# Transformer block with style modulation, attention and top-2 mixture of eight experts

A Trainium2 kernel in raw Bass, and a series of changes to it. Each change is traced through the code, then its result is given.

The kernel runs 32 batches of 128 tokens through a software pipeline of slots, in which every engine walks the same slot numbers from -4 to 38 and works on a batch or pair at its own lag. SP loads inputs, masks and biases and stages the split queries and keys through `part_scr`; PE, ACT, DVE and Pool share the projections, the softmax, the norms and the routing. Pool then scatters each token's two rows to per-expert regions of `rows_scr`, and a second loop over 72 tiles fetches expert weights into `w_now`, runs the two-layer expert and scatters the gated rows to `y_scr`. Many buffers are rings of two or four entries indexed by `ring`, and hand-written semaphores, most with counts computed from the batch, pair or tile number, order the engines and DMAs. Constants are filled by Pool's `step`, which raises `const_ready` by one for each.

## The inputs

The reference program's inputs, by name, type and shape:

~~~text
x: float32 [32, 128, 128]
itok_B_34_63: int32 [32]
fside_Bx16xSxS_0: float32 [32, 16, 128, 128]
itok_B_6_14: int32 [32]
mask_Bx1xSxS_bk0: bool [32, 1, 128, 128]
L0_cond_W_ada: float32 [128, 256]
L0_cond_b_ada: float32 [256]
L0_cond_Wq: float32 [128, 128]
L0_cond_bq: float32 [128]
L0_cond_Wk: float32 [128, 128]
L0_cond_bk: float32 [128]
L0_cond_Wv: float32 [128, 128]
L0_cond_bv: float32 [128]
L0_cond_Wo: float32 [128, 128]
L0_cond_bo: float32 [128]
L0_cond_W1: float32 [128, 512]
L0_cond_b1: float32 [512]
L0_cond_W2: float32 [512, 128]
L0_cond_b2: float32 [128]
L0_cond_g2: float32 [128]
L0_cond_beta2: float32 [128]
L1_cond_ln_g: float32 [128]
L1_cond_ln_b: float32 [128]
L1_cond_subj_emb: float32 [32, 64]
L1_cond_hyp_w1: float32 [64, 128]
L1_cond_hyp_b1: float32 [128]
L1_cond_hyp_w2: float32 [128, 128]
L1_cond_hyp_b2: float32 [128]
L1_cond_sty_w1: float32 [128, 64]
L1_cond_sty_b1: float32 [64]
L1_cond_sty_w2: float32 [64, 256]
L1_cond_sty_b2: float32 [256]
L1_cond_router_w: float32 [128, 8]
L1_cond_exp_w1: float32 [8, 128, 512]
L1_cond_exp_b1: float32 [8, 512]
L1_cond_exp_w2: float32 [8, 512, 128]
L1_cond_exp_b2: float32 [8, 128]
~~~

## The kernel

This version passes the check below. Parts that the changes do not touch are left out, as marked.

~~~python
from contextlib import ExitStack
import numpy as np
import concourse.bass as bass
from concourse import mybir
ALU = mybir.AluOpType
ACT = mybir.ActivationFunctionType
AX = mybir.AxisListType
F32 = mybir.dt.float32
BF16 = mybir.dt.bfloat16
I32 = mybir.dt.int32
U32 = mybir.dt.uint32
U8 = mybir.dt.uint8
P = 128
NB = 32
H, HD = 16, 8
FF = 512
NCH = FF // P
E = 8
TOPK = 2
SLOTS = 8
Q_PART = [0, 0, 0, 1, 1, 1, 2, 2]
K_PART = [0, 1, 2, 0, 1, 2, 0, 1]
BK = 64 + NCH
VC = HD + 1
VW = 8 * VC
MASKED = -3.0e38
W_WIDTH = [2 * P, P, P, P, P, P, 64, 8]
W_AT = [sum(W_WIDTH[:k]) for k in range(len(W_WIDTH))]
W_COLS = sum(W_WIDTH)
ROW = 138
DEST, GATE = 136, 137
TOKENS = NB * P
REGION = TOKENS + P
MAX_TILES = TOPK * TOKENS // P + E - 1
TILES = -(-MAX_TILES // 4) * 4
NOWHERE = 4 * TOPK * TOKENS
EPS, EPS_T = 1e-5, 1e-8
# ... lines 38 to 40 left out
N_COLS = 15
class At:
    def __init__(self, unit, i, c, count=None):
        self.unit, self.i, self.c = unit, i, c
        self.count = count or (NB if unit == 4 else NB // 2)
    @property
    def v(self):
        return self.i * self.unit + self.c
    def ring(self, r):
        return self.c % r
    def turn(self, r):
        return self.i * (self.unit // r) + self.c // r
    def __bool__(self):
        return not isinstance(self.i, int) or 0 <= self.v < self.count
class Slot:
    def __init__(self, i, b):
        self.i, self.b, self.odd = i, b, b % 2 == 1
    def tile(self, lag):
        return At(4, self.i, self.b - lag, TILES)
    def batch(self, lag):
        return At(4, self.i, self.b - lag)
    def pair(self, ahead):
        return At(2, self.i, (self.b + ahead) // 2)
def wait(eng, sem, value):
    if not isinstance(value, int) or value > 0:
        eng.wait_ge(sem, value)
def wait_first(eng, *options):
    for exists, sem, value in options:
        if exists:
            wait(eng, sem, value)
            return
def settle(eng, n):
    if not isinstance(n.i, int):
        eng.nop(nofuse=True)
FIRST_SLOT, LOOP_FROM, LOOP_TO, LAST_SLOT = -4, 2, 6, 38
def all_slots(eng, slot, after=None):
    for s in range(FIRST_SLOT, 4 * LOOP_FROM):
        slot(Slot(s // 4, s % 4))
        if after and s in after:
            after[s]()
    with eng.Fori(LOOP_FROM, LOOP_TO) as i:
        for b in range(4):
            slot(Slot(i, b))
    for s in range(4 * LOOP_TO, LAST_SLOT + 1):
        slot(Slot(s // 4, s % 4))
def all_tiles(eng, slot):
    for s in range(0, 8):
        slot(Slot(s // 4, s % 4))
# ... lines 89 to 93 left out
def build(nc, a, out, phases=3):
    ctx = ExitStack()
    with ctx:
        def sb(name, shape, dt=F32):
            return ctx.enter_context(nc.sbuf_tensor(name, shape, dt))
        def sem(name):
            return ctx.enter_context(nc.semaphore(name))
        part_scr = nc.dram_tensor("part_scr", (2, 6, P, 2 * P), BF16, kind="Internal").ap()
        rows_scr = nc.dram_tensor("rows_scr", (E * REGION, ROW), F32, kind="Internal").ap()
        y_scr = nc.dram_tensor("y_scr", (TOPK * TOKENS + P, P), F32, kind="Internal").ap()
# ... lines 104 to 170 left out
        h_2 = sb("h_2", [P, P])
        up_t = sb("up_t", [P, NCH, P])
        act_1 = sb("act_1", [P, NCH, P])
        z_3 = sb("z_3", [P, P])
        h_t = sb("h_t", [P, 2, P])
        h_f = sb("h_f", [P, P])
        row = sb("row", [P, 2, TOPK, ROW])
        stat_f = sb("stat_f", [P, 2, 6])
        stat_2, stat_3, stat_t = (sb(n, [P, 6]) for n in ("stat_2", "stat_3", "stat_t"))
        mv_f = sb("mv_f", [P, 2, 2, 2])
        mv_2, mv_3, mv_t = (sb(n, [P, 2, 2]) for n in ("mv_2", "mv_3", "mv_t"))
        rs_f = sb("rs_f", [P, 2, 2])
        rs_2, rs_3, rs_t = (sb(n, [P, 2]) for n in ("rs_2", "rs_3", "rs_t"))
# ... lines 184 to 188 left out
        hot = sb("hot", [P, 2, TOPK, E])
        hot_b = sb("hot_b", [P, E], BF16)
        count = sb("count", [P, E])
        pos = sb("pos", [P, E])
        pick = sb("pick", [P, TOPK, E])
        slot_f = sb("slot_f", [P, TOPK])
        slot_i = sb("slot_i", [P, 2, TOPK], I32)
        def res(n):
            return resid[:, bass.ds(n.v, 1), :].rearrange("p o d -> p (o d)")
        def bank(name):
            return ctx.enter_context(nc.psum_tensor(name, [P, 512], F32))
        s_ps = [bank("s_ps0"), bank("s_ps1")]
        t_ps = [bank("t_ps0"), bank("t_ps1")]
# ... lines 202 to 220 left out
         v_hf, v_route, v_pos) = (
            sem(n) for n in ("v_statf", "v_xn", "v_xb", "v_v", "v_part", "v_s", "v_ctx", "v_x2", "v_n2",
                             "v_u", "v_gelu", "v_x3", "v_z", "v_statt", "v_hf", "v_route", "v_pos"))
        v_gates = sem("v_gates")
        v_mv, v_posc, v_hf3, v_rt = sem("v_mv"), sem("v_posc"), sem("v_hf3"), sem("v_rt")
        (g_rf, g_r2, g_r3, g_rt, g_sub, g_b2) = (sem(n) for n in ("g_rf", "g_r2", "g_r3", "g_rt", "g_sub", "g_b2"))
        g_rows = [sem(f"g_rows{r}") for r in range(2)]
        z_rows, z_rows_sp, z_rows_act, t_tab, mp_tab = sem("z_rows"), sem("z_rows_sp"), sem("z_rows_act"), sem("t_tab"), sem("mp_tab")
        b1_ready = sem("b1_ready")
        B1_STEPS = 14
        CONSTS = 27
        PADS_POOL, PADS_SP = 1, 4
        TAB_STEPS = 15
# ... lines 234 to 239 left out
        N_C, N_E, N_W = 3, 3 + E, 8
        PART = P * 2 * P
# ... lines 242 to 244 left out
        def _(sp):
            def load(dst, src, sem_):
                sp.dma_start(dst, src).then_inc(sem_, 16)
# ... lines 248 to 259 left out
            def load_x(j):
                wait(sp, v_xn, 2 * (j.v - 1))
                settle(sp, j)
                sp.dma_start(x_in[:, j.ring(2)], a["x"][bass.ds(j.v * 2, 2)].rearrange("b t d -> t b d")).then_inc(
                    x_loaded[j.ring(2)], 16)
            def load_mask(j):
                wait(sp, a_mask, j.v - 1)
                settle(sp, j)
                sp.dma_start(mask_u8[:, j.ring(2)], a["mask"][bass.ds(j.v * 2, 2)].rearrange("b q k -> q b k")).then_inc(
                    mask_loaded[j.ring(2)], 16)
            def load_bias(n):
                wait(sp, p_t, 4 * (n.v - 3))
                settle(sp, n)
                for h0 in (0, 8):
                    sp.dma_start(score[:, n.ring(4), h0:h0 + 8],
                                 a["bias"][bass.ds(n.v, 1), h0:h0 + 8].rearrange("o h q k -> q (o h) k")).then_inc(
                        bias_loaded[n.ring(4)], 16)
            def store_parts(j):
                if not isinstance(j.v, int) or j.v >= 2:
                    sp.wait_ge(stack_loaded[j.ring(2)], 16 * 12 * (j.turn(2)))
                settle(sp, j)
                sp.wait_ge(v_part, 4 * (j.v + 1))
                settle(sp, j)
                for half in range(2):
                    sp.dma_start(part_scr[j.ring(2), 3 * half:3 * half + 3].rearrange("a p t -> p a t"),
                                 qk_p[:, :, half, :]).then_inc(parts_stored, 16)
            def load_stack(j):
                r = j.ring(2)
                sp.wait_ge(parts_stored, 32 * (j.v + 1))
                settle(sp, j)
                wait(sp, p_s, 8 * (j.v - 1))
                settle(sp, j)
                base = r * 6 * PART
                for hh in range(2):
                    for s0, n_sl in ((0, 3), (3, 3), (6, 2)):
                        rows = slice(64 * hh + HD * s0, 64 * hh + HD * (s0 + n_sl))
                        q_src = bass.AP(tensor=part_scr.tensor, offset=base + Q_PART[s0] * PART + hh * 64 * 2 * P,
                                        ap=[[0, n_sl], [8 * 2 * P, HD], [1, 8 * 2 * P]])
                        k_src = bass.AP(tensor=part_scr.tensor, offset=base + 3 * PART + hh * 64 * 2 * P,
                                        ap=[[PART, n_sl], [8 * 2 * P, HD], [1, 8 * 2 * P]])
                        sp.dma_start(q_st[rows, r].rearrange("p a t -> p (a t)"), q_src).then_inc(stack_loaded[r], 16)
                        sp.dma_start(k_st[rows, r, hh].rearrange("p a t -> p (a t)"), k_src).then_inc(stack_loaded[r], 16)
            load_mask(At(2, 0, 0))
            load_bias(At(4, 0, 0))
            load_bias(At(4, 0, 1))
            def load_experts():
                sp.dma_start(w_e[:, :, X_W1:X_W2], a["exp_w1"].rearrange("e p n -> p e n")).then_inc(e_loaded, 16)
                for e in range(E):
                    sp.dma_start(w_e[:, e, X_W2:X_B1].rearrange("p (c n) -> p c n", c=NCH),
                                 a["exp_w2"][e].rearrange("(c p) n -> p c n", p=P)).then_inc(e_loaded, 16)
                sp.dma_start(w_e[:, :, X_B1:X_B2], a["exp_b1"]).then_inc(e_loaded, 16)
                sp.dma_start(w_e[:, :, X_B2:EXPERT],
                             a["exp_b2"].rearrange("(o e) n -> o e n", o=1).broadcast_to((P, E, P))).then_inc(e_loaded, 16)
            def slot(s):
# ... lines 314 to 316 left out
                    j = s.pair(8)
                    if not isinstance(j.v, int) or j.v >= 2:
                        load_x(j)
                if not s.odd:
                    if s.pair(2):
                        load_stack(s.pair(2))
                    if s.pair(2) and not (isinstance(s.i, int) and s.pair(2).v == 0):
                        load_mask(s.pair(2))
                if s.batch(-2) and not (isinstance(s.i, int) and s.batch(-2).v < 2):
                    load_bias(s.batch(-2))
                if s.odd and s.pair(3):
                    store_parts(s.pair(3))
            all_slots(sp, slot)
            sp.wait_ge(t_tab, 2)
            for e in range(PADS_SP, E):
                first = sp.value_load(pad_i[0:1, e:e + 1], min_val=0, max_val=E * REGION - P)
                sp.dma_start(rows_scr[bass.ds(first, P), :], zero_row[:, :]).then_inc(z_rows_sp, 16)
            for r in range(2):
                sp.wait_ge(g_rows[r], 32 * NB // 2)
            sp.wait_ge(z_rows, 16 * PADS_POOL)
            sp.wait_ge(z_rows_sp, 16 * (E - PADS_SP))
            sp.wait_ge(z_rows_act, 16 * (PADS_SP - PADS_POOL))
            sp.wait_ge(t_tab, TAB_STEPS)
            def load_rows(n):
                wait(sp, mp_t, n.v - 3)
                settle(sp, n)
                wait(sp, mv_meta, n.v - 3)
                settle(sp, n)
                first = sp.value_load(tab[0:1, 1, bass.ds(n.v, 1)], min_val=0, max_val=E * REGION - P)
                sp.dma_start(rows_in[:, n.ring(4)], rows_scr[bass.ds(first, P), :]).then_inc(rows_loaded[n.ring(4)], 16)
            load_rows(At(4, 0, 0, TILES))
            load_rows(At(4, 0, 1, TILES))
            def tile_slot(s):
                if s.tile(-2):
                    load_rows(s.tile(-2))
            all_tiles(sp, tile_slot)
            for r in range(4):
                sp.wait_ge(y_out[r], 16 * TILES // 4)
            for c in range(4):
                for k in range(TOPK):
# ... lines 357 to 365 left out
        def _(pool):
            def step(ins, n):
                ins.then_inc(const_ready, 1)
                pool.wait_ge(const_ready, n)
            step(nc.gpsimd.memset(ident[:], 0.0), 1)
            step(nc.gpsimd.affine_select(out=ident[:], in_=ident[:], compare_op=ALU.not_equal, fill=1.0, base=0,
# ... lines 372 to 384 left out
                                allow_small_or_imprecise_dtypes=True), 10)
            step(nc.gpsimd.iota(base_e[:], pattern=[[-(REGION // P), E]], base=0, channel_multiplier=0,
                                allow_small_or_imprecise_dtypes=True), 11)
            step(nc.gpsimd.memset(run[:], 0.0), 12)
            step(nc.gpsimd.memset(zero_row[:], 0.0), 13)
            step(nc.gpsimd.memset(zero_row[:, DEST:DEST + 1], float(NOWHERE)), 14)
            def sub(n, half):
                pool.wait_ge(v_s, 4 * n.v + 2 * half + 2)
                h0 = 8 * half
                sl = score[:, n.ring(4), h0:h0 + 8, :]
                nc.gpsimd.tensor_tensor(sl, sl, top[:, n.ring(2), h0:h0 + 8].unsqueeze(2).broadcast_to((P, 8, P)),
                                        ALU.subtract).then_inc(g_sub, 1)
            def slot(s):
# ... lines 398 to 404 left out
                if n:
                    wait(pool, v_x3, 4 * (n.v - 1) + 1)
                    nc.gpsimd.tensor_tensor(x_2b[:], res(n), b2_bc, ALU.add).then_inc(g_b2, 1)
                n = s.batch(4)
                if n:
# ... lines 410 to 413 left out
                if n:
                    pool.wait_ge(v_gates, 2 * n.v + 2)
                    pool.wait_ge(v_pos, 2 * n.v + 2)
                    settle(pool, n)
                    for k in range(TOPK):
                        nc.gpsimd.indirect_dma_start(
                            rows_scr[:, :], bass.IndirectOffsetOnAxis(ap=slot_i[:, n.ring(2), k:k + 1], axis=0),
                            row[:, n.ring(2), k, :], None).then_inc(g_rows[n.ring(2)], 16)
                if s.batch(0):
                    sub(s.batch(0), 0)
                n = s.batch(4)
                if n:
                    pool.wait_ge(v_statt, 3 * n.v + 3)
                    nc.gpsimd.tensor_tensor(rs_t[:, n.ring(2):n.ring(2) + 1], mv_t[:, n.ring(2), 1:2], m_half[:, 0:1],
# ... lines 428 to 448 left out
            for e in range(PADS_POOL):
                nc.gpsimd.indirect_dma_start(rows_scr[:, :], bass.IndirectOffsetOnAxis(ap=pad_i[:, e:e + 1], axis=0),
                                             zero_row[:, :], None).then_inc(z_rows, 16)
            def tile_slot(s):
                n = s.tile(3)
                if n:
                    pool.wait_ge(ma_y, n.v + 1)
                    settle(pool, n)
                    nc.gpsimd.indirect_dma_start(
                        y_scr[:, :], bass.IndirectOffsetOnAxis(ap=dest_i[:, n.ring(4):n.ring(4) + 1], axis=0),
                        y_g[:, n.ring(4)], None, bounds_check=TOPK * TOKENS - 1,
                        oob_is_err=False).then_inc(y_out[n.ring(4)], 16)
            all_tiles(pool, tile_slot)
        @block.scalar
        def _(act):
            def once(ins):
                ins.then_inc(pre_act, 1)
# ... lines 466 to 471 left out
            def style_1():
                act.wait_ge(pre_pe, 4)
                once(nc.scalar.activation(pre[:, 7], t_ps[0][:, 0:NB], ACT.Relu, bias=cols[:, C_HB1:C_HB1 + 1]))
            def style_2():
                act.wait_ge(pre_pe, 5)
                once(nc.scalar.activation(pre[:, 8], t_ps[1][:, 0:NB], ACT.Identity, bias=cols[:, C_HB2:C_HB2 + 1]))
            def style_3():
                act.wait_ge(pre_pe, 6)
                once(nc.scalar.activation(pre[0:64, 9], c_ps[0:64, 0:NB], ACT.Relu, bias=cols[0:64, C_SB1:C_SB1 + 1]))
            def style_4():
                act.wait_ge(pre_pe, 8)
                once(nc.scalar.activation(beta[:], t_ps[1][:, 0:NB], ACT.Identity, bias=cols[:, C_SB2B:C_SB2B + 1]))
            def style_5():
                act.wait_ge(style_dve, 4)
                once(nc.scalar.activation(pre[:, 10], pre[:, 1], ACT.Exp))
                act.wait_ge(pre_act, 8)
                once(nc.scalar.activation(pre[:, 11], pre[:, 10], ACT.Ln, bias=1.0))
            def exps(n, c):
                act.wait_ge(p_t, 4 * n.v + c + 1)
                wait(act, p_pv, 4 * n.v + c - 1)
                nc.scalar.activation(prob[:, c % 2], t_ps[c % 2][:, :], ACT.Exp).then_inc(a_exp, 1)
            def slot(s):
                n = s.batch(2)
                if n:
                    act.wait_ge(p_pv, 4 * n.v + 4)
                    wait(act, p_den, n.v)
                    nc.scalar.activation(ctx_u[:, :], c_ps[0:VW, 0:2 * P], ACT.Copy).then_inc(a_c, 1)
                n = s.batch(6)
                if n:
                    act.wait_ge(p_rr, n.v + 1)
                    wait(act, g_rows[n.ring(2)], 32 * n.turn(2))
                    nc.scalar.activation(row[:, n.ring(2), :, 0:P + E],
                                         m0[:, 0:P + E].unsqueeze(1).broadcast_to((P, TOPK, P + E)),
                                         ACT.Copy).then_inc(a_rr, 1)
                p = s.batch(1)
                if p:
                    exps(p, 0)
                if not s.odd and s.pair(4):
# ... lines 510 to 514 left out
                    for b in range(2):
                        nc.scalar.activation(x_t[:, j.ring(2), b * P:(b + 1) * P], m0[:, b * P:(b + 1) * P],
                                             ACT.Identity, bias=shift[:, bass.ds(j.v * 2 + b, 1)],
                                             scale=scale1[:, bass.ds(j.v * 2 + b, 1)]).then_inc(a_xt, 1)
                if s.odd and s.pair(3):
                    j = s.pair(3)
# ... lines 521 to 523 left out
                    nc.scalar.activation(qk_f[:, 0:2 * P], m0[:, 0:2 * P], ACT.Identity,
                                         bias=cols[:, C_BQ:C_BQ + 1], scale=float(HD) ** -0.5).then_inc(a_qk, 1)
                    nc.scalar.activation(qk_f[:, 2 * P:4 * P], m0[:, 2 * P:4 * P], ACT.Identity,
                                         bias=cols[:, C_BK:C_BK + 1]).then_inc(a_qk, 1)
# ... lines 528 to 563 left out
                if n:
                    act.wait_ge(v_route, 3 * n.v + 2)
                    nc.scalar.activation(gate[:, 1:2], gate[:, 0:1], ACT.Tanh, scale=0.5).then_inc(a_gate, 1)
                if s.odd and s.pair(1):
                    j = s.pair(1)
                    act.wait_ge(mask_loaded[j.ring(2)], 16 * (j.turn(2) + 1))
                    wait(act, p_s, 8 * (j.v - 1))
                    nc.scalar.activation(mask_b[:, j.ring(2)], mask_u8[:, j.ring(2)], ACT.Copy,
# ... lines 572 to 576 left out
            for e in range(PADS_POOL, PADS_SP):
                first = act.value_load(pad_i[0:1, e:e + 1], min_val=0, max_val=E * REGION - P)
                act.dma_start(rows_scr[bass.ds(first, P), :], zero_row[:, :]).then_inc(z_rows_act, 16)
            act.wait_ge(t_tab, TAB_STEPS)
            def tile_slot(s):
                n = s.tile(0)
                if n:
                    act.wait_ge(mp_t, n.v + 1)
                    wait(act, mp_up, n.v - 1)
                    nc.scalar.activation(h_mt[:, n.ring(2)], t_ps[n.ring(2)][:, 0:P], ACT.Copy).then_inc(ma_ht, 1)
                n = s.tile(1)
                if n:
                    act.wait_ge(mp_up, n.v + 1)
                    wait(act, mp_dn, n.v - 1)
                    for c in range(NCH):
                        ins = nc.scalar.activation(hid[:, n.ring(2), c], s_ps[n.ring(2)][:, c * P:(c + 1) * P], ACT.Relu,
                                                   bias=w_now[n.ring(4)][:, X_B1 + c:X_B1 + c + 1])
                    ins.then_inc(ma_relu, 1)
                n = s.tile(2)
                if n:
                    act.wait_ge(mv_y, n.v + 1)
                    wait(act, y_out[n.ring(4)], 16 * n.turn(4))
                    nc.scalar.activation(y_g[:, n.ring(4)], y_b[:, n.ring(2)], ACT.Copy,
                                         scale=gate_m[:, n.ring(4):n.ring(4) + 1]).then_inc(ma_y, 1)
            all_tiles(act, tile_slot)
        @block.vector
        def _(dve):
            seen = [0]
            def once(ins):
                ins.then_inc(pre_dve, 1)
                seen[0] += 1
                dve.wait_ge(pre_dve, seen[0])
            def stats_f(j, between=()):
                r = j.ring(2)
                dve.wait_ge(x_loaded[r], 16 * (j.turn(2) + 1))
                settle(dve, j)
                for b in range(2):
                    nc.vector.bn_stats(stat_f[:, b], x_in[:, r, b]).then_inc(v_statf, 1)
                dve.wait_ge(v_statf, 4 * j.v + 2)
                settle(dve, j)
                for b in range(2):
                    nc.vector.bn_aggr(mv_f[:, r, b], stat_f[:, b]).then_inc(v_mv, 1)
                while between:
                    between.pop(0)()
                dve.wait_ge(v_mv, 2 * j.v + 2)
                wait(dve, g_rf, j.v - 1)
                nc.vector.tensor_scalar(mv_f[:, r, :, 1], mv_f[:, r, :, 1], EPS, None, ALU.add).then_inc(v_statf, 2)
            stats_f(At(2, 0, 0))
            dve.wait_ge(c_loaded, 16 * N_C)
            dve.wait_ge(const_ready, 10)
            once(nc.vector.tensor_copy(pre[:, 0], ints[:, 0]))
            once(nc.vector.tensor_scalar(pre[:, 0], pre[:, 0], 0.01, 4000.0, ALU.mult, ALU.mult))
# ... lines 629 to 641 left out
            nc.vector.tensor_scalar(pre[:, 2], cols[:, C_PHASE:C_PHASE + 1].broadcast_to((P, NB)), two_pi, None,
                                    ALU.mult).then_inc(dve_const, 1)
            dve.wait_ge(dve_const, 1)
            nc.vector.tensor_tensor(pre[:, 4], pre[:, 3], pre[:, 2], ALU.add).then_inc(dve_const, 1)
            dve.wait_ge(dve_const, 2)
            once(nc.vector.tensor_scalar(pre[:, 4], pre[:, 4], float(np.float32(3.1415925)),
                                         -float(np.float32(3.1415925)), ALU.min, ALU.max))
# ... lines 649 to 655 left out
            def style(ins):
                styled[0] += 1
                ins.then_inc(style_dve, 1)
                dve.wait_ge(style_dve, styled[0])
            def style_0():
                dve.wait_ge(pre_pe, 3)
                style(nc.vector.tensor_copy(pre[0:64, 3], c_ps[0:64, 0:NB]))
# ... lines 663 to 681 left out
            def scores(n, c, *between):
                between = list(between) + [None] * (4 - len(between))
                if n:
                    if c == 0:
                        dve.wait_ge(bias_loaded[n.ring(4)], 32 * (n.turn(4) + 1))
                        wait(dve, g_sub, 2 * (n.v - 1))
                    dve.wait_ge(p_s, 4 * n.v + c + 1)
                    settle(dve, n)
                for k, step in enumerate(between):
                    if n:
                        h = 4 * c + k
                        ins = nc.vector.tensor_tensor_reduce(
                            score[:, n.ring(4), h, :], s_ps[c % 2][:, k * P:(k + 1) * P], score[:, n.ring(4), h, :],
                            1.0, -3.4e38, ALU.add, ALU.max, top[:, n.ring(2), h:h + 1])
                        if k == 3:
                            ins.then_inc(v_s, 1)
                    if step:
                        step()
# ... lines 700 to 702 left out
                def first():
                    if k == 4:
                        dve.wait_ge(s_, k * n.v + 1)
                        settle(dve, n)
                    nc.vector.bn_stats(st[:], src).then_inc(s_, 1)
                def second():
                    dve.wait_ge(s_, k * n.v + k - 2)
                    settle(dve, n)
                    nc.vector.bn_aggr(mv[:, n.ring(2)], st[:]).then_inc(s_, 1)
                def third():
                    dve.wait_ge(s_, k * n.v + k - 1)
                    nc.vector.tensor_scalar(mv[:, n.ring(2), 1:2], mv[:, n.ring(2), 1:2], eps, None,
                                            ALU.add).then_inc(s_, 1)
# ... lines 716 to 718 left out
            def make(ins):
                made[0] += 1
                ins.then_inc(b1_ready, 1)
                dve.wait_ge(b1_ready, made[0])
            def b1_part(k):
                rows = slice(32 * k, 32 * k + NCH)
                if k == 0:
                    dve.wait_ge(w_loaded, 16 * N_W)
                    make(nc.vector.memset(b1_p[:], 0.0))
                    make(nc.vector.memset(sel[:], 0.0))
                src = b1_f[rows]
                for m in range(k):
                    make(nc.vector.tensor_copy(b1_t[rows, m], src))
                    make(nc.vector.tensor_tensor(b1_r[rows, m], src, b1_t[rows, m], ALU.subtract))
                    src = b1_r[rows, m]
                make(nc.vector.tensor_copy(b1_p[rows], src))
                make(nc.vector.tensor_copy(sel[rows], ident_b[rows, rows].unsqueeze(2).broadcast_to((NCH, NCH, P))))
            def slot(s):
# ... lines 737 to 748 left out
                if n:
                    dve.wait_ge(v_posc, 5 * n.v + 1)
                    nc.vector.tensor_tensor(count[:], m1[:, E:2 * E], count[:], ALU.add).then_inc(v_pos, 1)
                n = s.batch(4)
                scores(s.batch(0), 0, *(stats(n, res(n), stat_3, mv_3, EPS, v_x3, 4) if n else ()))
# ... lines 754 to 756 left out
                    wait(dve, p_n2, n.v)
                    nc.vector.tensor_scalar(n_2[:], res(n), mv_2[:, n.ring(2), 0:1],
                                            rs_2[:, n.ring(2):n.ring(2) + 1], ALU.subtract, ALU.mult).then_inc(v_n2, 1)
                n = s.batch(7)
                if n:
                    dve.wait_ge(a_gate, n.v + 1)
                    wait(dve, g_rows[n.ring(2)], 32 * n.turn(2))
                    for k in range(TOPK):
                        nc.vector.tensor_scalar(row[:, n.ring(2), k, GATE:GATE + 1], gate[:, 1:2], k - 0.5, 0.5,
                                                ALU.mult, ALU.add).then_inc(v_gates, 1)
                n = s.batch(2)
                if n:
                    dve.wait_ge(p_den, n.v + 1)
                    c9 = m1[:, 0:2 * VW].rearrange("p (h c) -> p h c", c=VC)
                    nc.vector.reciprocal(r_den[:], c9[:, :, HD]).then_inc(v_ctx, 1)
                    dve.wait_ge(v_ctx, 2 * n.v + 1)
                    wait(dve, p_ct, n.v)
                    nc.vector.tensor_tensor(ctx_n[:].rearrange("p (h d) -> p h d", d=HD), c9[:, :, 0:HD],
                                            r_den[:].unsqueeze(2).broadcast_to((P, H, HD)), ALU.mult).then_inc(v_ctx, 1)
                n = s.batch(7)
                if n:
                    hot_n = hot[:, n.ring(2)]
                    def pick_rows(n=n, hot_n=hot_n):
                        nc.vector.tensor_tensor(pick[:], hot_n, pos[:].unsqueeze(1).broadcast_to((P, TOPK, E)),
                                                ALU.mult).then_inc(v_posc, 1)
                    def sum_rows(n=n):
                        dve.wait_ge(v_posc, 5 * n.v + 2)
                        nc.vector.tensor_reduce(slot_f[:], pick[:], AX.X, ALU.add).then_inc(v_posc, 1)
                    def put_dest(n=n):
                        nc.vector.tensor_copy(row[:, n.ring(2), :, DEST],
                                              dest_tab[:, bass.ds(n.v, 1), :]).then_inc(v_posc, 2)
                    def put_rows(n=n):
                        dve.wait_ge(v_posc, 5 * n.v + 5)
                        nc.vector.tensor_copy(slot_i[:, n.ring(2)], slot_f[:]).then_inc(v_pos, 1)
                    scores(s.batch(0), 1, pick_rows, sum_rows, put_dest, put_rows)
                else:
                    scores(s.batch(0), 1)
                if not s.odd and s.pair(4):
                    j = s.pair(4)
                    dve.wait_ge(p_xb, j.v + 1)
                    nc.vector.tensor_tensor(resid[:, bass.ds(j.v * 2, 2), :],
                                            m0[:, 0:2 * P].rearrange("p (b d) -> p b d", b=2),
                                            bo_bc.unsqueeze(1).broadcast_to((P, 2, P)), ALU.add).then_inc(v_xb, 1)
                if s.odd and s.pair(1):
                    j = s.pair(1)
                    dve.wait_ge(p_v, j.v + 1)
                    if isinstance(j.v, int) and j.v == 0:
                        dve.wait_ge(const_ready, CONSTS)
                    for b in range(2):
                        r = (2 * j.c + b) % 4
                        wait(dve, p_pv, 4 * (j.v * 2 + b - 3))
                        dst = bass.AP(tensor=v_pad, offset=r * 2 * 8 * VW,
                                      ap=[[4 * 2 * 8 * VW, P], [8 * VW, 2], [VW + VC, 8], [1, HD]])
                        nc.vector.tensor_tensor(dst, m0[:, b * P:(b + 1) * P].rearrange("p (t h d) -> p t h d", t=2, d=HD),
# ... lines 811 to 825 left out
                    dve.wait_ge(g_r3, n.v + 1)
                    wait(dve, p_zt, n.v)
                    nc.vector.tensor_scalar(z_3[:], res(n), mv_3[:, n.ring(2), 0:1],
                                            rs_3[:, n.ring(2):n.ring(2) + 1], ALU.subtract, ALU.mult).then_inc(v_z, 1)
                n = s.batch(6)
                if n:
                    lg = row[:, n.ring(2), 0, P:P + E]
                    dve.wait_ge(a_rr, n.v + 1)
                    settle(dve, n)
                    nc.vector.max(top8[:], lg).then_inc(v_rt, 1)
                    def find(n=n, lg=lg):
                        dve.wait_ge(v_rt, 4 * n.v + 1)
                        settle(dve, n)
                        nc.vector.max_index(ix8[:], top8[:], lg).then_inc(v_rt, 1)
                        wait(dve, a_gate, n.v)
                        nc.vector.tensor_tensor(gate[:, 0:1], top8[:, 1:2], top8[:, 0:1],
                                                ALU.subtract).then_inc(v_route, 2)
                    def to_float(n=n):
                        dve.wait_ge(v_rt, 4 * n.v + 2)
                        nc.vector.tensor_copy(ix_f[:], ix8[:, 0:TOPK]).then_inc(v_rt, 1)
                    def one_hot(n=n):
                        dve.wait_ge(v_rt, 4 * n.v + 3)
                        nc.vector.tensor_tensor(hot[:, n.ring(2)], ix_f[:].unsqueeze(2).broadcast_to((P, TOPK, E)),
                                                iota_e[:].unsqueeze(1).broadcast_to((P, TOPK, E)),
                                                ALU.is_equal).then_inc(v_rt, 1)
# ... lines 851 to 888 left out
                if chain:
                    chain.pop(0)()
                if not s.odd and s.pair(6):
                    stats_f(s.pair(6), chain)
                for step in chain:
                    step()
            def tile_rounding():
                dve.wait_ge(const_ready, 11)
                nc.vector.tensor_scalar(base_e[:], base_e[:], 0.5 - 0.5 / P, None, ALU.add).then_inc(dve_const, 1)
            all_slots(dve, slot, {-4: lambda: (style_0(), tile_rounding()), -2: lambda: b1_part(0), -1: lambda: b1_part(1),
                                  0: style_4, 1: style_5, 2: lambda: b1_part(2)})
            steps = [0]
            def table(ins, n=1):
                steps[0] += n
                ins.then_inc(t_tab, n)
                dve.wait_ge(t_tab, steps[0])
            V = nc.vector
            dve.wait_ge(v_pos, 2 * NB)
            dve.wait_ge(const_ready, 12)
            table(V.tensor_scalar(pad_f[:], count[:], iota_p[:, 0:1], None, ALU.add))
            table(V.tensor_copy(pad_i[:], pad_f[:]))
# ... lines 910 to 918 left out
            table(V.scalar_tensor_tensor(tc[:, 2:3], iota_p[:], float(P), tc[:, 1:2], ALU.mult, ALU.add))
            table(V.tensor_tensor(tc[:, 3:4], tc[:, 2:3], count[:, E - 1:E], ALU.min))
            dve.wait_ge(mp_tab, 1)
            table(V.tensor_copy(tab[:], c_ps[0:1, 0:2 * P].rearrange("p (k t) -> p k t", k=2)))
            assert steps[0] == TAB_STEPS
            dve.wait_ge(e_loaded, 16 * N_E)
            def tile_slot(s):
                n = s.tile(0)
                if n:
                    r = n.ring(4)
                    e = dve.value_load(tab[0:1, 0, bass.ds(n.v, 1)], min_val=0, max_val=E - 1)
                    wait(dve, mv_y, n.v - 3)
                    nc.vector.tensor_copy(w_now[r], w_e[:, bass.ds(e, 1), :].rearrange("p o f -> p (o f)")).then_inc(mv_w, 1)
                n = s.tile(2)
                if n:
                    dve.wait_ge(mp_dn, n.v + 1)
                    wait(dve, ma_y, n.v - 1)
                    nc.vector.tensor_tensor(y_b[:, n.ring(2)], [m0, m1][n.ring(2)][:, 0:P],
                                            w_now[n.ring(4)][:, X_B2:EXPERT], ALU.add).then_inc(mv_y, 1)
                n = s.tile(0)
                if n:
                    r = n.ring(4)
                    dve.wait_ge(rows_loaded[r], 16 * (n.turn(4) + 1))
                    wait(dve, y_out[r], 16 * n.turn(4))
                    nc.vector.tensor_copy(dest_i[:, r:r + 1], rows_in[:, r, DEST:DEST + 1])
                    nc.vector.tensor_copy(gate_m[:, r:r + 1], rows_in[:, r, GATE:GATE + 1]).then_inc(mv_meta, 1)
            all_tiles(dve, tile_slot)
            for c in range(4):
# ... lines 947 to 952 left out
        def _(pe):
# ... lines 954 to 961 left out
            def style_1():
                pe.wait_ge(style_dve, 1)
                mm(t_ps[0][:, 0:NB], hyp_w1, pre[0:64, 3], start=True, stop=True).then_inc(pre_pe, 1)
            def style_2():
                pe.wait_ge(pre_act, 4)
                mm(t_ps[1][:, 0:NB], hyp_w2, pre[:, 7], start=True, stop=True).then_inc(pre_pe, 1)
            def style_3():
                pe.wait_ge(pre_act, 5)
                mm(c_ps[0:64, 0:NB], sty_w1, pre[:, 8], start=True, stop=True).then_inc(pre_pe, 1)
                pe.wait_ge(const_ready, 18)
            def style_4():
                pe.wait_ge(pre_act, 6)
# ... lines 974 to 976 left out
                pe.wait_ge(pre_act, 7)
                pe.wait_ge(const_ready, CONSTS)
            def scores(n, c):
                j_r, b = (n.c // 2) % 2, n.c % 2
                if c == 0:
                    pe.wait_ge(stack_loaded[j_r], 16 * 12 * (n.i + n.c // 4 + 1))
                    pe.wait_ge(a_mask, n.i * 2 + n.c // 2 + 1)
                wait(pe, v_s, 4 * n.v + c - 1)
                ps = s_ps[c % 2]
                mm(ps[:, :], ident_b[:], mask_b[:, j_r, b].unsqueeze(1).broadcast_to((P, 4, P)), start=True, stop=False,
                   skip_group_check=True)
                for k in range(2):
                    pr = 2 * c + k
                    ins = mm(ps[:, k * 2 * P:(k + 1) * 2 * P], q_st[:, j_r, pr, b * P:(b + 1) * P],
                             k_st[:, j_r, :, pr, b * P:(b + 1) * P], start=False, stop=True,
                             skip_group_check=True)
                ins.then_inc(p_s, 1)
            def turn(n, c):
                if c % 2 == 0:
                    pe.wait_ge(g_sub, 2 * n.v + c // 2 + 1)
                wait(pe, a_exp, 4 * n.v + c - 1)
                for k in range(4):
                    ins = pe.transpose(t_ps[c % 2][:, k * P:(k + 1) * P], score[:, n.ring(4), 4 * c + k, :], ident[:])
                ins.then_inc(p_t, 1)
            def values(n, c):
# ... lines 1002 to 1009 left out
                ins.then_inc(p_pv, 1)
            def slot(s):
                n, p = s.batch(0), s.batch(1)
                if p:
# ... lines 1014 to 1031 left out
                if s.batch(2):
                    d = s.batch(2)
                    pe.wait_ge(a_c, d.v + 1)
                    wait_first(pe, (s.batch(7), v_pos, 2 * s.batch(7).v + 1), (s.batch(3), v_x2, 4 * s.batch(3).v + 1))
                    for t in range(2):
                        ins = pe.transpose(m1[:, t * VW:(t + 1) * VW], ctx_u[:, t * P:(t + 1) * P], ident[0:VW, 0:VW])
# ... lines 1038 to 1081 left out
                if s.batch(4):
                    d = s.batch(4)
                    pe.wait_ge(v_z, d.v + 1)
                    wait_first(pe, (not s.odd and s.pair(4), v_xb, s.pair(4).v + 1),
                               (s.odd and s.pair(1), v_v, 2 * s.pair(1).v + 2), rr6, zt5)
                    pe.transpose(m0[:, 0:P], z_3[:], ident[:]).then_inc(p_zt, 1)
# ... lines 1088 to 1103 left out
                if s.batch(6):
                    d = s.batch(6)
                    pe.wait_ge(v_route, 3 * d.v + 3)
                    wait_first(pe, (s.batch(2), v_x2, 4 * s.batch(2).v + 1), (s.batch(7), v_pos, 2 * s.batch(7).v + 1))
                    mm(m1[:, 0:E], before[:], hot_b[:], start=True, stop=True)
                    mm(m1[:, E:2 * E], ones_b[:], hot_b[:], start=True, stop=True).then_inc(p_pos, 1)
# ... lines 1110 to 1117 left out
            all_slots(pe, slot, {-3: style_1, -2: style_2, -1: style_3, 0: style_4,
                                 2: lambda: pe.wait_ge(b1_ready, B1_STEPS)})
            pe.wait_ge(t_tab, TAB_STEPS - 1)
            mm(c_ps[0:1, 0:P], tc[:, 0:1], ident[:], start=True, stop=True)
# ... lines 1122 to 1124 left out
            def tile_slot(s):
                n = s.tile(1)
                if n:
                    pe.wait_ge(ma_ht, n.v + 1)
                    pe.wait_ge(mv_w, n.v + 1)
                    wait(pe, ma_relu, n.v - 1)
                    for c in range(NCH):
                        ins = mm(s_ps[n.ring(2)][:, c * P:(c + 1) * P], w_now[n.ring(4)][:, X_W1 + c * P:X_W1 + (c + 1) * P],
                                 h_mt[:, n.ring(2)], start=True, stop=True)
                    ins.then_inc(mp_up, 1)
                n = s.tile(0)
                if n:
                    pe.wait_ge(rows_loaded[n.ring(4)], 16 * (n.turn(4) + 1))
                    wait(pe, ma_ht, n.v - 1)
                    pe.transpose(t_ps[n.ring(2)][:, 0:P], rows_in[:, n.ring(4), 0:P], ident[:]).then_inc(mp_t, 1)
                n = s.tile(2)
                if n:
                    pe.wait_ge(ma_relu, n.v + 1)
                    wait(pe, mv_y, n.v - 1)
                    for c in range(NCH):
                        ins = mm([m0, m1][n.ring(2)][:, 0:P], hid[:, n.ring(2), c],
                                 w_now[n.ring(4)][:, X_W2 + c * P:X_W2 + (c + 1) * P],
                                 start=(c == 0), stop=(c == NCH - 1))
                    ins.then_inc(mp_dn, 1)
            all_tiles(pe, tile_slot)
def kernel(**inputs):
    import concourse.bacc as _bacc
    from concourse.bass_utils import run_bass_kernel_spmd as _run
    def heads_last(w):
        return w.reshape(w.shape[:-1] + (8, 2, HD)).transpose(*range(w.ndim - 1), w.ndim, w.ndim + 1, w.ndim - 1).reshape(
            w.shape)
# ... lines 1156 to 1182 left out
    a = {k[3:-5]: nc.dram_tensor(k, v.shape, mybir.dt.from_np(v.dtype), kind="ExternalInput").ap()
         for k, v in arrays.items()}
    out = nc.dram_tensor("out_0_dram", (NB, P, P), F32, kind="ExternalOutput").ap()
# ... lines 1186 to 1189 left out
~~~

## The check

Each version is built for the chip and then run in the instruction-level simulator with its race detector on. The run must end, and the outputs must be finite and agree with the reference within bounds. A version can fail by a data race (a PSUM bank conflict among them), a semaphore race, a deadlock, NaN or inf, wrong values, a read of memory that it has not written, or a refusal by the build. The simulator fills memory that was never written with NaN and refuses most reads of bytes that still belong to an earlier tile.

## Change 1, to the kernel above

~~~diff
--- before.py
+++ after.py
@@ -299,9 +299,6 @@
                                         ap=[[PART, n_sl], [8 * 2 * P, HD], [1, 8 * 2 * P]])
                         sp.dma_start(q_st[rows, r].rearrange("p a t -> p (a t)"), q_src).then_inc(stack_loaded[r], 16)
                         sp.dma_start(k_st[rows, r, hh].rearrange("p a t -> p (a t)"), k_src).then_inc(stack_loaded[r], 16)
-            load_mask(At(2, 0, 0))
-            load_bias(At(4, 0, 0))
-            load_bias(At(4, 0, 1))
             def load_experts():
                 sp.dma_start(w_e[:, :, X_W1:X_W2], a["exp_w1"].rearrange("e p n -> p e n")).then_inc(e_loaded, 16)
                 for e in range(E):
@@ -320,9 +317,9 @@
                 if not s.odd:
                     if s.pair(2):
                         load_stack(s.pair(2))
-                    if s.pair(2) and not (isinstance(s.i, int) and s.pair(2).v == 0):
+                    if s.pair(2):
                         load_mask(s.pair(2))
-                if s.batch(-2) and not (isinstance(s.i, int) and s.batch(-2).v < 2):
+                if s.batch(-2):
                     load_bias(s.batch(-2))
                 if s.odd and s.pair(3):
                     store_parts(s.pair(3))
@@ -922,13 +919,15 @@
             table(V.tensor_copy(tab[:], c_ps[0:1, 0:2 * P].rearrange("p (k t) -> p k t", k=2)))
             assert steps[0] == TAB_STEPS
             dve.wait_ge(e_loaded, 16 * N_E)
+            def fetch_expert(n):
+                e = dve.value_load(tab[0:1, 0, bass.ds(n.v, 1)], min_val=0, max_val=E - 1)
+                wait(dve, mv_y, n.v - 3)
+                nc.vector.tensor_copy(w_now[n.ring(4)], w_e[:, bass.ds(e, 1), :].rearrange("p o f -> p (o f)")).then_inc(
+                    mv_w, 1)
+            fetch_expert(At(4, 0, 0, TILES))
             def tile_slot(s):
-                n = s.tile(0)
-                if n:
-                    r = n.ring(4)
-                    e = dve.value_load(tab[0:1, 0, bass.ds(n.v, 1)], min_val=0, max_val=E - 1)
-                    wait(dve, mv_y, n.v - 3)
-                    nc.vector.tensor_copy(w_now[r], w_e[:, bass.ds(e, 1), :].rearrange("p o f -> p (o f)")).then_inc(mv_w, 1)
+                if s.tile(-1):
+                    fetch_expert(s.tile(-1))
                 n = s.tile(2)
                 if n:
                     dve.wait_ge(mp_dn, n.v + 1)
~~~

The change moves the first mask load and first two bias loads from before SP's slots into them, and lets DVE fetch each expert's weights one tile ahead. Two things are to be checked: whether `fetch_expert` overwrites a `w_now` slot only after its earlier tile's last reader, with a reachable `mv_y` wait, and whether SP's slots issue the first `load_mask` and `load_bias` calls exactly once, without circular waits.

`fetch_expert` overwrites `w_now[n.ring(4)]`, whose earlier tile is n-4, behind `wait(dve, mv_y, n.v - 3)`. The addition of `X_B2` for tile n-4 raises `mv_y` to n-3 and reads that slot last: it waited on `mp_dn`, the down matmul on `ma_relu`, and the Relu on `mp_up`. In slot s the fetch serves tile s+1 and needs count s-2, whose addition DVE issued in slot s-1 through `s.tile(2)`. `mv_w` still counts tiles in order.

On SP, `s.pair(2)` is -1 in slot -4 and 0 in slot -2, while `s.batch(-2)` gives 0 in slot -2 and 1 in slot -1, so each first load goes out once. Before them stands `parts_stored` at 32, fed by the two stores of `store_parts` in slot -3 after `v_part` reaches 4. ACT fills `qk_f` for pair 0 in slot -3 and first awaits `mask_loaded` in slot -1. PE awaits `a_mask` after `stack_loaded`, and DVE awaits `bias_loaded` in the call that also awaits `p_s`; neither engine gets past that point without that stack. No circle forms.

Verdict: it passes the check.

Result: the version passed the check.

## Change 2, to the kernel above

~~~diff
--- before.py
+++ after.py
@@ -892,10 +892,16 @@
                     stats_f(s.pair(6), chain)
                 for step in chain:
                     step()
-            def tile_rounding():
+            def pad_values():
                 dve.wait_ge(const_ready, 11)
                 nc.vector.tensor_scalar(base_e[:], base_e[:], 0.5 - 0.5 / P, None, ALU.add).then_inc(dve_const, 1)
-            all_slots(dve, slot, {-4: lambda: (style_0(), tile_rounding()), -2: lambda: b1_part(0), -1: lambda: b1_part(1),
+                nc.vector.memset(v_pad[:].rearrange("p r t h c -> p (r t h c)"), 0.0).then_inc(dve_const, 1)
+                dve.wait_ge(dve_const, 4)
+                for r in range(4):
+                    for t in range(2):
+                        nc.vector.memset(bass.AP(tensor=v_pad, offset=(r * 2 + t) * 8 * VW + HD,
+                                                 ap=[[4 * 2 * 8 * VW, P], [VW + VC, 8], [1, 1]]), 1.0).then_inc(dve_const, 1)
+            all_slots(dve, slot, {-4: lambda: (style_0(), pad_values()), -2: lambda: b1_part(0), -1: lambda: b1_part(1),
                                   0: style_4, 1: style_5, 2: lambda: b1_part(2)})
             steps = [0]
             def table(ins, n=1):
~~~

The change replaces `tile_rounding` with `pad_values`, which also has DVE zero `v_pad` and write its columns of ones. Two things are to be checked: whether every DVE write of `v_pad` in `pad_values` is ordered against any Pool write of the same bytes, and whether `dve_const` reaches 4 only once the zero memset of `v_pad` has completed.

Pool's `step` raises `const_ready` by one per constant, and `CONSTS = 27`. In DVE's slots the first write of `v_pad`, at `j.v == 0`, stands behind `dve.wait_ge(const_ready, CONSTS)`: DVE had already awaited 11 in `tile_rounding`, so this guard implies a Pool fill of those bytes after that count, sure to be finished at 27. `pad_values` runs after slot -4 behind `dve.wait_ge(const_ready, 11)`, the count that the `base_e` iota raises. Its zero memset covers all of `v_pad` 16 counts short of that guard, and the diff gives Pool no new wait. Pool's fill and DVE's memset write the same bytes unordered.

In the printed lines `dve_const` gets one each from the `two_pi` product, the addition into `pre[:, 4]`, `base_e` and the zero memset. Count 4 needs all four, and an increment attached to an engine instruction fires on completion, as the Trainium skill states under PSUM — Partial Sum Buffer. The eight column writes follow the zeros, so this place holds.

That orders DVE only against itself. If Pool's constants are the same, the values may still come out right, for the data write still waits for 27; the race detector refuses the unordered pair all the same.

Verdict: it fails with a data race.

Result: the version failed with a data race.

~~~text
RaceCondition: Single-core race (core 0)
WRITE(v_pad) without proper synchronization with prior op WRITE(v_pad) which is Pool instruction #25, but this WRITE is only synchronized with Pool instructions through #20.
Prior Instruction I-858 :  PL Memset wait:S[const_ready]>=18 out=[dt.float32@v_pad_set:[[4608, 128], [1, 4608]]] mode=Const constant=0  update:S[const_ready]++1
Current Instruction I-2802 : DVE Memset out=[dt.float32@v_pad_set:[[4608, 128], [1, 4608]]] mode=Const constant=0  update:S[dve_const]++1
~~~

## Change 3, on top of change 1

~~~diff
--- before.py
+++ after.py
@@ -174,7 +174,7 @@
         z_3 = sb("z_3", [P, P])
         h_t = sb("h_t", [P, 2, P])
         h_f = sb("h_f", [P, P])
-        row = sb("row", [P, 2, TOPK, ROW])
+        row = sb("row", [P, 4, TOPK, ROW])
         stat_f = sb("stat_f", [P, 2, 6])
         stat_2, stat_3, stat_t = (sb(n, [P, 6]) for n in ("stat_2", "stat_3", "stat_t"))
         mv_f = sb("mv_f", [P, 2, 2, 2])
@@ -192,7 +192,7 @@
         pos = sb("pos", [P, E])
         pick = sb("pick", [P, TOPK, E])
         slot_f = sb("slot_f", [P, TOPK])
-        slot_i = sb("slot_i", [P, 2, TOPK], I32)
+        slot_i = sb("slot_i", [P, 4, TOPK], I32)
         def res(n):
             return resid[:, bass.ds(n.v, 1), :].rearrange("p o d -> p (o d)")
         def bank(name):
@@ -224,7 +224,7 @@
         v_gates = sem("v_gates")
         v_mv, v_posc, v_hf3, v_rt = sem("v_mv"), sem("v_posc"), sem("v_hf3"), sem("v_rt")
         (g_rf, g_r2, g_r3, g_rt, g_sub, g_b2) = (sem(n) for n in ("g_rf", "g_r2", "g_r3", "g_rt", "g_sub", "g_b2"))
-        g_rows = [sem(f"g_rows{r}") for r in range(2)]
+        g_rows = [sem(f"g_rows{r}") for r in range(4)]
         z_rows, z_rows_sp, z_rows_act, t_tab, mp_tab = sem("z_rows"), sem("z_rows_sp"), sem("z_rows_act"), sem("t_tab"), sem("mp_tab")
         b1_ready = sem("b1_ready")
         B1_STEPS = 14
@@ -299,6 +299,9 @@
                                         ap=[[PART, n_sl], [8 * 2 * P, HD], [1, 8 * 2 * P]])
                         sp.dma_start(q_st[rows, r].rearrange("p a t -> p (a t)"), q_src).then_inc(stack_loaded[r], 16)
                         sp.dma_start(k_st[rows, r, hh].rearrange("p a t -> p (a t)"), k_src).then_inc(stack_loaded[r], 16)
+            load_mask(At(2, 0, 0))
+            load_bias(At(4, 0, 0))
+            load_bias(At(4, 0, 1))
             def load_experts():
                 sp.dma_start(w_e[:, :, X_W1:X_W2], a["exp_w1"].rearrange("e p n -> p e n")).then_inc(e_loaded, 16)
                 for e in range(E):
@@ -317,9 +320,9 @@
                 if not s.odd:
                     if s.pair(2):
                         load_stack(s.pair(2))
-                    if s.pair(2):
+                    if s.pair(2) and not (isinstance(s.i, int) and s.pair(2).v == 0):
                         load_mask(s.pair(2))
-                if s.batch(-2):
+                if s.batch(-2) and not (isinstance(s.i, int) and s.batch(-2).v < 2):
                     load_bias(s.batch(-2))
                 if s.odd and s.pair(3):
                     store_parts(s.pair(3))
@@ -328,8 +331,8 @@
             for e in range(PADS_SP, E):
                 first = sp.value_load(pad_i[0:1, e:e + 1], min_val=0, max_val=E * REGION - P)
                 sp.dma_start(rows_scr[bass.ds(first, P), :], zero_row[:, :]).then_inc(z_rows_sp, 16)
-            for r in range(2):
-                sp.wait_ge(g_rows[r], 32 * NB // 2)
+            for r in range(4):
+                sp.wait_ge(g_rows[r], 32 * NB // 4)
             sp.wait_ge(z_rows, 16 * PADS_POOL)
             sp.wait_ge(z_rows_sp, 16 * (E - PADS_SP))
             sp.wait_ge(z_rows_act, 16 * (PADS_SP - PADS_POOL))
@@ -414,8 +417,8 @@
                     settle(pool, n)
                     for k in range(TOPK):
                         nc.gpsimd.indirect_dma_start(
-                            rows_scr[:, :], bass.IndirectOffsetOnAxis(ap=slot_i[:, n.ring(2), k:k + 1], axis=0),
-                            row[:, n.ring(2), k, :], None).then_inc(g_rows[n.ring(2)], 16)
+                            rows_scr[:, :], bass.IndirectOffsetOnAxis(ap=slot_i[:, n.ring(4), k:k + 1], axis=0),
+                            row[:, n.ring(4), k, :], None).then_inc(g_rows[n.ring(4)], 16)
                 if s.batch(0):
                     sub(s.batch(0), 0)
                 n = s.batch(4)
@@ -496,8 +499,8 @@
                 n = s.batch(6)
                 if n:
                     act.wait_ge(p_rr, n.v + 1)
-                    wait(act, g_rows[n.ring(2)], 32 * n.turn(2))
-                    nc.scalar.activation(row[:, n.ring(2), :, 0:P + E],
+                    wait(act, g_rows[n.ring(4)], 32 * n.turn(4))
+                    nc.scalar.activation(row[:, n.ring(4), :, 0:P + E],
                                          m0[:, 0:P + E].unsqueeze(1).broadcast_to((P, TOPK, P + E)),
                                          ACT.Copy).then_inc(a_rr, 1)
                 p = s.batch(1)
@@ -757,9 +760,9 @@
                 n = s.batch(7)
                 if n:
                     dve.wait_ge(a_gate, n.v + 1)
-                    wait(dve, g_rows[n.ring(2)], 32 * n.turn(2))
+                    wait(dve, g_rows[n.ring(4)], 32 * n.turn(4))
                     for k in range(TOPK):
-                        nc.vector.tensor_scalar(row[:, n.ring(2), k, GATE:GATE + 1], gate[:, 1:2], k - 0.5, 0.5,
+                        nc.vector.tensor_scalar(row[:, n.ring(4), k, GATE:GATE + 1], gate[:, 1:2], k - 0.5, 0.5,
                                                 ALU.mult, ALU.add).then_inc(v_gates, 1)
                 n = s.batch(2)
                 if n:
@@ -780,11 +783,11 @@
                         dve.wait_ge(v_posc, 5 * n.v + 2)
                         nc.vector.tensor_reduce(slot_f[:], pick[:], AX.X, ALU.add).then_inc(v_posc, 1)
                     def put_dest(n=n):
-                        nc.vector.tensor_copy(row[:, n.ring(2), :, DEST],
+                        nc.vector.tensor_copy(row[:, n.ring(4), :, DEST],
                                               dest_tab[:, bass.ds(n.v, 1), :]).then_inc(v_posc, 2)
                     def put_rows(n=n):
                         dve.wait_ge(v_posc, 5 * n.v + 5)
-                        nc.vector.tensor_copy(slot_i[:, n.ring(2)], slot_f[:]).then_inc(v_pos, 1)
+                        nc.vector.tensor_copy(slot_i[:, n.ring(4)], slot_f[:]).then_inc(v_pos, 1)
                     scores(s.batch(0), 1, pick_rows, sum_rows, put_dest, put_rows)
                 else:
                     scores(s.batch(0), 1)
@@ -826,7 +829,7 @@
                                             rs_3[:, n.ring(2):n.ring(2) + 1], ALU.subtract, ALU.mult).then_inc(v_z, 1)
                 n = s.batch(6)
                 if n:
-                    lg = row[:, n.ring(2), 0, P:P + E]
+                    lg = row[:, n.ring(4), 0, P:P + E]
                     dve.wait_ge(a_rr, n.v + 1)
                     settle(dve, n)
                     nc.vector.max(top8[:], lg).then_inc(v_rt, 1)
~~~

The change deepens `row`, `slot_i` and `g_rows` from two slots to four and puts the first mask and bias loads back before SP's slots. Two things are to be checked: whether ACT, DVE and Pool all index `row`, `slot_i` and `g_rows` by the same ring and turn, and whether SP's final waits on `g_rows` equal the total each of the four semaphores receives.

ACT fills `row[:, n.ring(4), :, 0:P + E]`, DVE reads `lg` and writes gate, destination and `slot_i` through `n.ring(4)`, and Pool scatters from `n.ring(4)` and raises `g_rows[n.ring(4)]`. Two scatters of 16 give 32 per batch. Batch n reuses the slot of batch n-4, and `n.turn(4)` is n // 4, so `32 * n.turn(4)` counts every earlier scatter from that slot. ACT and DVE both wait for it before writing; DVE's wait precedes `put_dest` and `put_rows`. Pool reads after `v_gates` and `v_pos` reach 2n+2, and `put_rows`, the second `v_pos`, follows `put_dest` through `v_posc` at 5n+5.

`NB` is 32, so each semaphore serves 8 batches and receives 8 * 32 = 256. SP waits for `32 * NB // 4`, also 256, on all four.

The guards `s.pair(2).v == 0` and `s.batch(-2).v < 2` keep the slots from repeating mask 0 and biases 0 and 1. The early loads' own waits come to -1, -12 and -8, which `wait` drops.

Verdict: it passes the check.

Result: the version passed the check.

## Change 4, to the kernel above

~~~diff
--- before.py
+++ after.py
@@ -299,9 +299,6 @@
                                         ap=[[PART, n_sl], [8 * 2 * P, HD], [1, 8 * 2 * P]])
                         sp.dma_start(q_st[rows, r].rearrange("p a t -> p (a t)"), q_src).then_inc(stack_loaded[r], 16)
                         sp.dma_start(k_st[rows, r, hh].rearrange("p a t -> p (a t)"), k_src).then_inc(stack_loaded[r], 16)
-            load_mask(At(2, 0, 0))
-            load_bias(At(4, 0, 0))
-            load_bias(At(4, 0, 1))
             def load_experts():
                 sp.dma_start(w_e[:, :, X_W1:X_W2], a["exp_w1"].rearrange("e p n -> p e n")).then_inc(e_loaded, 16)
                 for e in range(E):
@@ -320,9 +317,9 @@
                 if not s.odd:
                     if s.pair(2):
                         load_stack(s.pair(2))
-                    if s.pair(2) and not (isinstance(s.i, int) and s.pair(2).v == 0):
+                    if s.pair(2):
                         load_mask(s.pair(2))
-                if s.batch(-2) and not (isinstance(s.i, int) and s.batch(-2).v < 2):
+                if s.batch(-2):
                     load_bias(s.batch(-2))
                 if s.odd and s.pair(3):
                     store_parts(s.pair(3))
~~~

The change removes SP's early loads of the first mask and first two biases and lets the ordinary slots issue them. Two things are to be checked: whether the slots from `FIRST_SLOT` on issue `load_mask` for pair 0 and `load_bias` for batches 0 and 1 exactly once, and whether the `parts_stored` wait in `load_stack`, now ahead of them, depends on none of those loads.

`FIRST_SLOT` is -4, and slot s has `i` = s // 4 and `b` = s % 4. In even slots `s.pair(2)` is 2 * i + (b + 2) // 2: -1 in slot -4, 0 in slot -2, 1 in slot 0. `s.batch(-2)` is s + 2: negative before slot -2, then 0, then 1 in slot -1. Negative values are false by `__bool__`, so mask 0 and biases 0 and 1 are each issued once, and their own waits, -1, -12 and -8, are dropped by `wait`.

In slot -2 `load_stack` first awaits `parts_stored` at 32. `store_parts` for pair 0 issues two stores of 16 in slot -3, after `v_part` reaches 4. ACT copies pair 0 into `qk_f` in slot -3 and awaits `mask_loaded` only in slot -1. PE's `scores` awaits `a_mask` after `stack_loaded`, and DVE's `scores` first awaits `bias_loaded` in slot 0, where its `p_s` wait already depends on that stack. The chain into `parts_stored` ends ahead of every use of mask or bias.

Verdict: it passes the check.

Result: the version passed the check.
